# A change to a kernel

A Trainium2 kernel in raw Bass. Each change is traced through the code before it is run; then its result is given, and at the end why.

## The inputs

From the reference program:

~~~python
kernel_name = 'mk_early_fusion_d1_tok_img768_r4_623f56'
~~~

The reference program's inputs, by name, type and shape:

~~~text
x: float32 [32, 3, 112, 112]
txt: float32 [32, 32, 192]
L0_tok_pl_w: float32 [192, 3, 16, 16]
L0_tok_pl_b: float32 [192]
L0_tok_pl_dw: float32 [192, 1, 3, 3]
L0_tok_pl_pw: float32 [192, 192, 1, 1]
L0_tok_pl_pwb: float32 [192]
L0_tok_pg_w1: float32 [192, 768, 1, 1]
L0_tok_pg_b1: float32 [192]
L0_tok_pg_dw: float32 [192, 1, 3, 3]
L0_tok_pg_pw: float32 [192, 192, 1, 1]
L0_tok_pg_pwb: float32 [192]
L0_tok_pg_w2: float32 [192, 192, 1, 1]
L0_tok_pg_b2: float32 [192]
L0_tok_alpha: float32 [1, 192, 1, 1]
L0_tok_f1_dw: float32 [192, 1, 3, 3]
L0_tok_f1_pw: float32 [192, 192, 1, 1]
L0_tok_f1_pwb: float32 [192]
L0_tok_f2_dw: float32 [192, 1, 3, 3]
L0_tok_f2_pw: float32 [192, 192, 1, 1]
L0_tok_f2_pwb: float32 [192]
L0_tok_f3_dw: float32 [192, 1, 3, 3]
L0_tok_f3_pw: float32 [192, 192, 1, 1]
L0_tok_f3_pwb: float32 [192]
L0_tok_ln_g: float32 [192]
L0_tok_ln_b: float32 [192]
L0_tok_cls: float32 [1, 1, 192]
L0_attn_w_norm1: float32 [192]
L0_attn_W_in: float32 [384, 192]
L0_attn_W_gate: float32 [384, 192]
L0_attn_W_xproj: float32 [128, 384]
L0_attn_W_dt: float32 [384, 96]
L0_attn_b_dt: float32 [384]
L0_attn_A_log: float32 [384, 16]
L0_attn_D_skip: float32 [384]
L0_attn_W_out: float32 [192, 384]
L0_attn_w_ffn_norm: float32 [192]
L0_attn_W_up: float32 [512, 192]
L0_attn_W_gate_ffn: float32 [512, 192]
L0_attn_W_down: float32 [192, 512]
L0_ffn_ln1_g: float32 [192]
L0_ffn_ln1_b: float32 [192]
L0_ffn_in_proj_w: float32 [576, 192]
L0_ffn_in_proj_b: float32 [576]
L0_ffn_out_proj_w: float32 [192, 192]
L0_ffn_out_proj_b: float32 [192]
L0_ffn_ln2_g: float32 [192]
L0_ffn_ln2_b: float32 [192]
L0_ffn_router_w: float32 [8, 192]
L0_ffn_router_b: float32 [8]
L0_ffn_w1: float32 [8, 192, 768]
L0_ffn_b1: float32 [8, 768]
L0_ffn_w2: float32 [8, 768, 192]
L0_ffn_b2: float32 [8, 192]
~~~

## The kernel

This version passes the check below. Parts that the changes do not touch are left out, as marked.

~~~python
import itertools
from contextlib import ExitStack
import numpy as np
import concourse.bass as bass
from concourse import mybir
F32 = mybir.dt.float32
BF16 = mybir.dt.bfloat16
I32 = mybir.dt.int32
ALU = mybir.AluOpType
ACT = mybir.ActivationFunctionType
AX = mybir.AxisListType
B = 32
D = 192
HD = D // 2
# ... lines 15 to 17 left out
S = 1 + PATCHES + TXT
# ... lines 19 to 23 left out
    def __init__(self, eng, sem, base=0):
        self.eng, self.sem, self.base, self.n = eng, sem, base, 0
# ... lines 26 to 33 left out
def stack(base, *tensors):
    at = {}
    for name, size in tensors:
        at[name] = base
        base += -(-size // 32) * 32
    return at, base
# ... lines 40 to 42 left out
V_PL_PWB = 84
V_PG_PWB = 86
# ... lines 45 to 54 left out
V_B_DT = 108
# ... lines 56 to 59 left out
V_N = 121
CH = 4
# ... lines 62 to 69 left out
def tokenizer(nc, ctx, at, ps, H, vec, ident, eye, xcol, w_pl, w_pg, had, pw_mix, w96, vecs, pwb_row, lng_row, lnb_row, cls_row, txt):
    if True:
        def sb(name, shape, dt=F32):
            return nc.alloc_sbuf_tensor_at(name, shape, dt, offset=at[name])
        sems = []
        def sem(name):
            sems.append(ctx.enter_context(nc.semaphore(name)))
            return sems[-1]
# ... lines 78 to 252 left out
        def scalar(act, tail):
# ... lines 254 to 291 left out
            for w in range(WAVES):
# ... lines 293 to 305 left out
                if w < CH:
# ... lines 307 to 310 left out
                    for k in range(2):
                        act.activation(L2[:, k, w, :], psA[0:HD, k, 0:NP], ACT.Identity,
                                       bias=vec[0:HD, V_PL_PWB + k:V_PL_PWB + k + 1])
                        i = act.activation(LS[:, k, :], psA[0:HD, k, 0:NP], ACT.Identity,
                                           bias=gate[:, 6 + k:7 + k], scale=gate[:, 2 + k:3 + k])
                    i.then_inc(s_lev, 1)
                    act.wait_ge(s_g, w + 1)
                    for k in range(2):
                        i = act.activation(G2[:, k, :], psB[0:HD, k, 0:NP], ACT.Gelu,
                                           bias=vec[0:HD, V_PG_PWB + k:V_PG_PWB + k + 1])
                    i.then_inc(s_gev, 1)
                    act.wait_ge(s_w2, w + 1)
                    for k in range(2):
                        i = act.activation(TG[:, k, :], psA[0:HD, k, 0:NP], ACT.Identity,
                                           bias=gate[:, 4 + k:5 + k], scale=gate[:, k:k + 1])
# ... lines 326 to 334 left out
                if 0 <= w - 2 < CH:
# ... lines 336 to 339 left out
                    for k in range(2):
                        i = act.activation(R2[:, k, :], psA[0:HD, k, 0:NP], ACT.Relu,
                                           bias=vec[0:HD, V_F2_B + k:V_F2_B + k + 1])
                    i.then_inc(s_r2, 1)
        def vector(v, tail):
# ... lines 345 to 352 left out
            def take_rows(c):
                for n in range(c * IM // 2, (c + 1) * IM // 2):
                    v.wait_ge(s_f[2], n + 1)
                    v.tensor_tensor(T0[:, 2 * n:2 * n + 2, :], f3_bank[n % 3].rearrange("p (j c) -> p j c", j=2),
                                    rows[:, 0:1, :].broadcast_to([PATCHES, 2, D]), ALU.add).then_inc(s_t0, 1)
# ... lines 358 to 365 left out
            def norm_rows(c):
# ... lines 367 to 373 left out
                v.tensor_tensor(t, t, rows[:, 2:3, :].broadcast_to([PATCHES, IM, D]), ALU.add).then_inc(s_t1, 1)
# ... lines 375 to 409 left out
        def gpsimd(g, tail):
# ... lines 411 to 417 left out
            def add_up(k, w):
                n = tiles_before(w, k)
                out = DF[k][:, 1, 0:ROWS, :]
                for t in range(1, 9):
                    if t > 1:
                        g.wait_ge(s_sum, 8 * n + t - 1)
                    g.wait_ge(s_prod, 9 * n + t + 1)
                    a = prod[:, 9 * n % PRODUCTS] if t == 1 else out
                    g.tensor_tensor(out, a, prod[:, (9 * n + t) % PRODUCTS], ALU.add).then_inc(s_sum, 1)
# ... lines 427 to 456 left out
        tok = Stage()
        tok.sync, tok.tensor, tok.scalar, tok.vector, tok.gpsimd, tok.sems = sync, tensor, scalar, vector, gpsimd, sems
        tok.s_out, tok.s_cls, tok.s_t0, tok.s_lr, tok.s_sum, tok.s_dwf, tok.s_t1 = s_out, s_cls, s_t0, s_lr, s_sum, s_dwf, s_t1
        return tok
G = 4
N = G * S
ROUNDS = B // G
INNER = 384
NI = INNER // 128
STATE = 16
FFN = 512
NF = FFN // 128
EXPERTS = 8
TILES = B * S * 2 // 128 + EXPERTS - 1
RW = 208
CAP = -(-B * S // 128) * 128
BUCKET_ROWS = EXPERTS * CAP + 8 * 128
def at_least(eng, sem, value):
    if not isinstance(value, int) or value > 0:
        eng.wait_ge(sem, value)
HEADS = 12
DH = 16
DFF = 768
KF = DFF // 128
U32 = mybir.dt.uint32
GROUPS = ((0, 8), (8, 28), (28, 32))
def attention_front(nc, ctx, at, ps, H, vec, ident, w_qk, w_v, w_ao, w_r, rows_c, cst):
    def sb(name, shape, dt=F32):
        return nc.alloc_sbuf_tensor_at(name, shape, dt, offset=at[name])
    def sem(name):
        return ctx.enter_context(nc.semaphore(name))
# ... lines 488 to 495 left out
    s_w = sem("c_w"); s_cst = sem("c_cst"); s_qb = sem("c_qb"); s_x2 = sem("c_x2s"); s_tr = sem("c_tr"); s_x2T = sem("c_x2T")
# ... lines 497 to 499 left out
    def loads(sp):
        for dst, src in ((wqk, w_qk), (wv, w_v), (wao, w_ao), (wr, w_r), (cs, cst)):
            sp.dma_start(dst[:], src).then_inc(s_w, 16)
        sp.dma_start(bro[:], rows_c.rearrange("(a n) -> a n", a=1).broadcast_to([S, 2 * D + EXPERTS])).then_inc(s_w, 16)
    def fills(g):
        g.memset(nh[:], -0.5).then_inc(s_nh, 1)
        g.memset(V[:], 1.0).then_inc(s_cst, 1)
        g.memset(kB[:], 0.0).then_inc(s_cst, 1)
        g.memset(XS[:], 0.0).then_inc(s_cst, 1)
        g.memset(inc[:], 0.0).then_inc(s_cst, 1)
        g.wait_ge(s_nh, 1)
    def stats(v, own, n):
# ... lines 512 to 519 left out
        v.tensor_scalar(root[:, 1, a:b], mv[:, a:b, 1], 1.0 + 1e-5, 1e-5 * 1e-5, ALU.mult, ALU.add).then_inc(s_var, 1)
# ... lines 521 to 545 left out
    def scale_bias(act):
        act.activation(qb[:], vec[:, V_QB:V_QB + 3], ACT.Copy, scale=0.25).then_inc(s_qb, 1)
        act.wait_ge(s_qb, 1)
    def keep_rows(act, j, place):
        for k in range(2):
            act.wait_ge(s_tr, j * 2 + (k + 1))
            act.activation(x2T[:, k, :], ps[0:HD, place(f"RT{k}"), 0:N], ACT.Identity, bias=vec[0:HD, V_LN1_B + k:V_LN1_B + k + 1],
                           scale=vec[0:HD, V_LN1_G + k:V_LN1_G + k + 1]).then_inc(s_x2T, 1)
# ... lines 554 to 576 left out
    fr.s_w, fr.s_cst, fr.s_x2, fr.s_tr, fr.s_x2T, fr.s_q, fr.s_k, fr.s_qT, fr.s_kT, fr.s_v, fr.s_V, fr.s_r1 = (
        s_w, s_cst, s_x2, s_tr, s_x2T, s_q, s_k, s_qT, s_kT, s_v, s_V, s_r1)
    fr.loads, fr.fills, fr.stats, fr.roots, fr.rows_in, fr.turn, fr.project, fr.values = loads, fills, stats, roots, rows_in, turn, project, values
    fr.scale_bias, fr.keep_rows, fr.keep_queries, fr.keep_keys, fr.keep_values, fr.place = (
        scale_bias, keep_rows, keep_queries, keep_keys, keep_values, lambda name: BANKS[name])
    return fr
def mamba(nc, ctx, block, at, ps, tok, fr, H, vec, ident, w_zg, w_x, w_dt, a_log, w_o, w_ug, w_dn, onehot, b_d, xs):
    if True:
        def sb(name, shape, dt=F32):
# ... lines 586 to 591 stand in the diff
        wo = sb("wo", [128, NI, D]); wug = sb("wug", [HD, 2, 2, FFN]); wdn = sb("wdn", [128, NF, D])
        A = sb("A", [128, NI, STATE])
        oh = sb("oh", [HD, 2 * STATE]); sel = sb("sel", [HD, STATE, 128], BF16)
        zero = sb("b_zero", [128, RW])
        s_w = sem("b_w"); s_wA = sem("b_wA"); s_wo = sem("b_wo"); s_wug = sem("b_wug"); s_cst = sem("b_cst"); s_zero = sem("b_zs"); s_zf = sem("b_zf")
        s_own = sem("b_own"); s_left = sem("b_left"); s_var = sem("b_var"); s_root = sem("b_roots"); s_nh = sem("b_nhs"); nh = sb("b_nh", [S, 2, IM])
        RING = 4
        LONG = 4
# ... lines 600 to 607 stand in the diff
        y = sb("y", [128, NI * N]); x1 = sb("x1", [S, G, D]); hf = sb("hf", [S, G, D]); hfT = sb("hfT", [HD, 2, N])
        th = sb("th", [128, 2, N]); av = sb("av", [128, NF, N])
        ss = sb("b_ss", [S, G]); ms = sb("b_ms", [S, G]); rr = sb("b_rr", [S, G])
        SIDE, SIDE0, BANK_A, BANK_C, BANK_Y = 2, 6, 0, 2, 4
        HALF = NI * N // 2
        GROUP = 4
        s_A = sem("b_A"); s_A2 = sem("b_A2"); s_r1 = sem("b_r1s")
        s_hn = sem("b_hn"); s_tr = sem("b_tr"); s_hT = sem("b_hT"); s_gt = sem("b_gt"); s_zi = sem("b_zi")
        s_sg = sem("b_sg"); s_z = sem("b_z"); s_xp = [sem("b_xp0"), sem("b_xp1")]; s_dtin = sem("b_dtin"); s_hi = sem("b_hi")
# ... lines 617 to 623 stand in the diff
        def f2(t):
            return t.rearrange("p a b -> p (a b)")
        NONE = (None, 2, None, 0, 0)
        SIDE_TILES = [("O0", 0, s_x1, 2, 1), ("O1", 0, s_x1, 2, 2), ("RT0", 1, s_hT, 2, 1), ("RT1", 1, s_hT, 2, 2),
                      ("RG0", 1, s_z, 3, 1), ("RI0", 1, s_z, 3, 1), ("RG1", 1, s_z, 3, 2), ("RI1", 1, s_z, 3, 2),
                      ("RG2", 1, s_z, 3, 3), ("RI2", 1, s_z, 3, 3), ("X1", 1, s_R, 1, 1), ("X0", 1, s_dtin, 1, 1),
# ... lines 630 to 634 left out
        def bank(name):
            return SIDE0 + PLACE[name] % SIDE
        WIDE = {f"{w_}{m}": BANK_Y + (2 * m + k) % 4 for m in range(FFN // 128) for k, w_ in enumerate("GU")}
        WIDE.update(N0=BANK_Y, N1=BANK_Y + 1)
# ... lines 639 to 642 left out
        def program(engine, scan_first, step, pre, post, ending, side_first=False, done=(), late=lambda: None):
# ... lines 644 to 668 left out
        def _(sp):
            def tail(point):
                if point == "stages over":
                    for dst, src in ((wzg, w_zg), (wx, w_x), (wdt, w_dt), (oh, onehot)):
# ... lines 673 to 677 left out
            tok.sync(sp, tail)
            for j in range(ROUNDS):
                par = j % 2
                sp.wait_ge(s_Bs, j + 1)
                if j >= 2:
                    sp.wait_ge(s_bx, (j - 1) * STATE)
                sp.dma_start(b_d[par], Bs[:]).then_inc(s_bd, 16)
                sp.wait_ge(s_bd, 16 * (j + 1))
                for g in range(STATE // GROUP):
# ... lines 687 to 692 stand in the diff
                    sp.wait_ge(s_zero, 1)
                    sp.wait_ge(s_left, 4)
                    for s_ in tok.sems:
                        sp.sem_clear(s_)
                part = BUCKET_ROWS // ROUNDS
                sp.dma_start(xs[j * part:(j + 1) * part, :].rearrange("(n p) c -> p n c", p=128),
                             zero[:].rearrange("p (a c) -> p a c", a=1).broadcast_to([128, part // 128, RW])).then_inc(s_zf, 16)
            sp.wait_ge(s_dt, ROUNDS)
            sp.wait_ge(s_P3, ROUNDS)
# ... lines 702 to 704 stand in the diff
            sp.wait_ge(s_zf, 16 * ROUNDS)
        @block.tensor
        def _(pe):
            def free(name, mine, other):
                n = PLACE[name]
                side = SIDE_TILES[n][1]
                for back in range(1, len(SIDE_TILES) // SIDE + 1):
                    k = n - SIDE * back
                    _, kind, s_free, per, at = SIDE_TILES[k]
                    index = mine if kind == side else other
                    if kind == 2 or index is None:
                        continue
                    if k < 0:
                        index = index - 1
                    if not isinstance(index, int) or index >= 0:
                        pe.wait_ge(s_free, index * per + at)
# ... lines 721 to 728 left out
            def step_size(name, m, j, other):
                free(name, j, other)
                pe.matmul(ps[:, bank(name), 0:N], wdt[:, m * 128:(m + 1) * 128], dtin[:], start=True, stop=True).then_inc(s_dtp, 1)
            def pre(j, par, s, other):
# ... lines 733 to 735 left out
                if s in (3, 4, 5):
                    m = s - 3
                    if m == 0:
                        pe.wait_ge(s_cst, 1)
# ... lines 740 to 760 left out
            def post(p, par, s, other):
                if s in (1, 2):
                    h = s - 1
                    if h == 0:
                        pe.wait_ge(s_y, p + 1)
# ... lines 766 to 788 left out
                if s in (14, 15):
# ... lines 790 to 793 left out
                        free(f"N{h}", p, other)
                    for q in range(2):
                        c = (2 * h + q) * S
                        for k in range(NF):
# ... lines 798 to 808 stand in the diff
                pe.sem_inc(s_left, 1)
                pe.wait_ge(s_cst, 3)
# ... lines 811 to 817 stand in the diff
                    mm = pe.matmul(ps[:, BANK_Y + h, 0:HALF], ident[:], f2(hs[:, s % LONG])[:, h * HALF:(h + 1) * HALF],
# ... lines 819 to 826 stand in the diff
                pe.wait_ge(s_wug, 16)
            EARLY = (2, 3, 4)
            def tail(point):
                for s in EARLY:
# ... lines 831 to 856 left out
            tok.tensor(pe, tail)
            program(pe, first, step, pre, post, ending, side_first=True, done=EARLY, late=late)
        @block.scalar
        def _(act):
# ... lines 861 to 871 stand in the diff
                    if isinstance(j, int) and j == 0:
                        act.wait_ge(s_r1, 1)
                    for q in range(G):
                        h_, b = rows_of(j, q)
                        a = act.activation(hn[:, q, :], h_, ACT.Identity, bias=nb12[:, b], scale=r12[:, b])
                    a.then_inc(s_hn, 1)
                if s == 2:
                    for k in range(2):
                        act.wait_ge(s_tr, j * 2 + (k + 1))
                        act.activation(hT[:, k, :], ps[0:HD, bank(f"RT{k}"), 0:N], ACT.Identity, bias=0.0,
                                       scale=vec[0:HD, V_NORM1 + k:V_NORM1 + k + 1]).then_inc(s_hT, 1)
                if s in (3, 4, 5):
                    m = s - 3
                    act.wait_ge(s_gt, j * 3 + (m + 1))
                    act.activation(sg[:, m, :], ps[:, bank(f"RG{m}"), 0:N], ACT.Tanh, scale=0.5).then_inc(s_sg, 1)
# ... lines 887 to 893 stand in the diff
                if s == 7:
                    act.wait_ge(s_R, j + 1)
# ... lines 896 to 905 stand in the diff
                    act.wait_ge(s_u, j + 1)
                    act.activation(f2(ax[:]), f2(u[:]), ACT.Copy, bias=1.0).then_inc(s_w1, 1)
                    act.wait_ge(s_w1, j * 2 + 1)
                    act.activation(f2(ax[:]), f2(ax[:]), ACT.Copy, bias=-1.0).then_inc(s_w1, 1)
                if s == 11:
                    act.activation(f2(lnw[:]), f2(u[:]), ACT.Ln, bias=1.0).then_inc(s_c1, 1)
                if s == 14:
                    if other is not None:
                        act.wait_ge(s_x1, other * 2 + 2)
                    for q in range(G):
                        h_, b = rows_of(j, q)
                        act.activation(xl[:, par, q, :], h_, ACT.Identity, bias=nb1[:, b], scale=r1[:, b]).then_inc(s_xl, 1)
            def post(p, par, s, other):
                if s in (3, 4):
# ... lines 920 to 923 left out
                    if h == 1:
                        act.wait_ge(s_sq, p * G + G)
                        act.activation(ms[:], ss[:], ACT.Copy, bias=1e-6, scale=1.0 / D).then_inc(s_ms, 1)
# ... lines 927 to 931 left out
                if s == 7:
                    for k in range(2):
                        act.wait_ge(s_tr2, p * 2 + (k + 1))
                        act.activation(hfT[:, k, :], ps[0:HD, bank(f"PT{k}"), 0:N], ACT.Identity, bias=0.0,
                                       scale=vec[0:HD, V_FFN_NORM + k:V_FFN_NORM + k + 1]).then_inc(s_hfT, 1)
# ... lines 937 to 940 left out
            def decays(i, par, t):
                for h, parts in ((0, ((0, 0, G, 0), (1, 0, G // 2, N))), (1, ((1, G // 2, G, 0), (2, 0, G, N // 2)))):
# ... lines 943 to 950 left out
                    a.then_inc(s_ab, 1)
            def first():
                act.sem_inc(s_left, 1)
                act.wait_ge(s_A2, 1)
                act.activation(f2(A[:]), f2(A[:]), ACT.Exp).then_inc(s_A, 1)
                act.wait_ge(s_A, 1)
                act.activation(f2(A[:]), f2(A[:]), ACT.Copy, scale=-1.0).then_inc(s_A, 1)
                act.wait_ge(s_A, 2)
                act.wait_ge(s_cst, 3)
# ... lines 960 to 968 left out
            def ending(last):
# ... lines 970 to 977 left out
                act.wait_ge(fr.s_cst, 4)
# ... lines 979 to 987 left out
        def _(v):
# ... lines 989 to 991 left out
            def chunk_stats(c):
                a = slice(c * IM, (c + 1) * IM)
                v.wait_ge(tok.s_out[c], 16)
# ... lines 995 to 1002 left out
                own.did(v.tensor_scalar(negm[:, a], mv[:, a, 0], -1.0, None, ALU.mult))
                own.need(own.n)
                v.sem_inc(s_var, 1)
            def pre(j, par, s, other):
                if s in (3, 4, 5):
# ... lines 1008 to 1010 left out
                    v.scalar_tensor_tensor(z[:, par, m * N:(m + 1) * N], sg[:, m, :], 1.0, ps[:, bank(f"RI{m}"), 0:N],
                                           ALU.add, ALU.mult).then_inc(s_z, 1)
                if s == 6:
                    x_ = ps[:, bank("X1"), 0:N]
                    v.wait_ge(s_hi, j + 1)
                    v.tensor_tensor(R[:], x_[0:64], P3[0:64, par, :], ALU.subtract).then_inc(s_R, 1)
                if s == 10 and isinstance(j, int) and j == 0:
# ... lines 1018 to 1027 stand in the diff
            def drain(p, par):
                v.wait_ge(s_ys, p * STATE + STATE)
                for h, m, a, b in ((0, 0, 0, N), (0, 1, N, HALF), (1, 1, HALF, 2 * N), (1, 2, 2 * N, 3 * N)):
                    n = v.scalar_tensor_tensor(y[:, a:b], z[:, par, a:b], vec[:, V_DSKIP + m:V_DSKIP + m + 1],
                                               ps[:, BANK_Y + h, a - h * HALF:b - h * HALF], ALU.mult, ALU.add)
                n.then_inc(s_y, 1)
            def post(p, par, s, other):
                if s in (1, 2):
# ... lines 1036 to 1039 left out
                    v.tensor_tensor(x1[:, 2 * h:2 * h + 2, :], xl[:, par, 2 * h:2 * h + 2, :],
                                    ps[0:S, bank(f"O{h}"), 0:2 * D].rearrange("p (j c) -> p j c", j=2), ALU.add).then_inc(s_x1, 1)
                if s in (10, 11, 12, 13):
                    m = s - 10
                    v.wait_ge(s_th, p * 4 + (m + 1))
                    v.scalar_tensor_tensor(th[:, m % 2, :], th[:, m % 2, :], 1.0, ps[:, wide(f"G{m}", p), 0:N], ALU.add, ALU.mult).then_inc(s_tv, 1)
                    v.wait_ge(s_tv, p * 4 + (m + 1))
                    v.wait_ge(s_up, p * 4 + (m + 1))
                    v.scalar_tensor_tensor(av[:, m, :], th[:, m % 2, :], 0.5, ps[:, wide(f"U{m}", p), 0:N], ALU.mult, ALU.mult).then_inc(s_av, 1)
# ... lines 1049 to 1055 left out
            def scan(i, t):
                for h in range(2):
                    v.wait_ge(s_ab, 2 * (i * STATE + t) + (h + 1))
                    if h == 0:
                        v.wait_ge(s_bx, i * STATE + (t + 1))
                        at_least(v, s_ys, i * STATE + (t - LONG + 1))
                    c = slice(h * HALF, (h + 1) * HALF)
                    v.tensor_tensor_scan(f2(hs[:, t % LONG])[:, c], ps[:, BANK_A + h, 0:HALF], f2(Bx[:, t % RING])[:, c],
                                         0.0, ALU.mult, ALU.add).then_inc(s_scan, 1)
            def first():
# ... lines 1066 to 1076 stand in the diff
                    scan(i, s + 1)
            def tail(point):
                if point == "last but one taps":
                    v.wait_ge(tok.s_cls, 32)
                    chunk_stats(0)
                    v.wait_ge(s_w, 64)
                    v.tensor_scalar(wzg[:, :, 0, :], wzg[:, :, 0, :], 0.5, None, ALU.mult).then_inc(s_cst, 1)
                    v.tensor_copy(sel[:], oh[:, STATE:2 * STATE].rearrange("p (s a) -> p s a", a=1).broadcast_to([HD, STATE, 128])).then_inc(s_cst, 1)
                if point == "last wave":
                    v.wait_ge(tok.s_lr, CH)
# ... lines 1087 to 1089 left out
                if point == "last rows":
                    v.wait_ge(tok.s_t0, CH * IM // 2)
                    v.memset(ps[:, BANK_A:BANK_A + 2, :], 0.0).then_inc(s_cst, 1)
# ... lines 1093 to 1097 left out
            v.tensor_scalar(f2(A[:]), f2(A[:]), 80.0, None, ALU.min).then_inc(s_A2, 1)
            for c in range(1, CH):
                chunk_stats(c)
            def ending(last):
# ... lines 1102 to 1109 left out
                v.wait_ge(s_H, 2 * ROUNDS)
# ... lines 1111 to 1119 left out
                v.wait_ge(s_H, 2 * ROUNDS + 2)
                fr.stats(v, own, 2)
                v.wait_ge(fr.s_w, 16 * 6)
                v.wait_ge(fr.s_cst, 4)
# ... lines 1124 to 1126 left out
        def _(g):
            def chunk_roots(c):
# ... lines 1129 to 1132 left out
                g.tensor_tensor(nb[:, :, a], root[:, :, a], negm[:, a].rearrange("p (a b) -> p a b", a=1).broadcast_to([S, 2, IM]),
                                ALU.mult).then_inc(s_r1, 1)
            def pre(j, par, s, other):
                if s == 7:
                    g.wait_ge(s_mid, j + 1)
                    g.tensor_tensor(P3[0:32, par, :], R[0:32, :], Pm[:], ALU.subtract).then_inc(s_P3, 1)
                if s in (10, 11) and isinstance(j, int) and j == 0:
                    return
                if s == 10:
# ... lines 1142 to 1148 stand in the diff
                    g.tensor_tensor(f2(dt[:, par]), f2(ax[:]), f2(lnw[:]), ALU.add).then_inc(s_dt, 1)
                    g.wait_ge(s_dt, j + 1)
                    g.tensor_tensor(f2(dtz[:, par]), f2(dt[:, par]), z[:, par, :], ALU.mult).then_inc(s_dtz, 1)
            def post(p, par, s, other):
                if s == 4:
# ... lines 1154 to 1161 left out
            def inputs(i, par, t):
                if t % GROUP == 0:
                    g.wait_ge(s_Bb[t % STATE // GROUP], (i + t // STATE + 1) * 16)
                at_least(g, s_scan, 2 * (i * STATE + (t - RING + 1)))
# ... lines 1166 to 1168 left out
                g.tensor_tensor(Bx[:, t % RING], dtz[:, p],
                                Bb[:, p, t % STATE, :].rearrange("p (a n) -> p a n", a=1).broadcast_to([128, NI, N]),
                                ALU.mult).then_inc(s_bx, 1)
            def first():
                g.wait_ge(tok.s_dwf[2], CH)
# ... lines 1174 to 1180 stand in the diff
                chunk_roots(0)
            g.memset(nh[:], -0.5).then_inc(s_nh, 1)
            g.wait_ge(s_nh, 1)
            tok.gpsimd(g, tail)
            for c in range(1, CH):
                chunk_roots(c)
            g.memset(zero[:], 0.0).then_inc(s_zero, 1)
            def ending(last):
                g.wait_ge(s_bx, ROUNDS * STATE)
# ... lines 1190 to 1200 left out
def attention(nc, ctx, block, at, ps, fr, left, H, out, xs, W1, W2, te, to, ident, vec, w1d, w2d):
    if True:
        def sb(name, shape, dt=F32):
            return nc.alloc_sbuf_tensor_at(name, shape, dt, offset=at[name])
        def sem(name):
            return ctx.enter_context(nc.semaphore(name))
        mv, r1, r12, nh, wqk, wv, wao, wr, bro, cs = fr.mv, fr.r1, fr.r12, fr.nh, fr.wqk, fr.wv, fr.wao, fr.wr, fr.bro, fr.cs
        kB, V, XS, inc, turned, x2, x2T, qT = fr.kB, fr.V, fr.XS, fr.inc, fr.turned, fr.x2, fr.x2T, fr.qT
        s_w, s_cst, s_x2, s_tr, s_x2T, s_q, s_k, s_qT, s_kT, s_v, s_V, s_r1 = (
# ... lines 1210 to 1234 left out
        SIDE_TILES = [("RT0", FRONT, s_x2T, 2, 1), ("RT1", FRONT, s_x2T, 2, 2), ("NT0", NEWS, s_xnT, 2, 1), ("NT1", NEWS, s_xnT, 2, 2),
# ... lines 1236 to 1239 left out
        def bank(name):
            return SIDE0 + PLACE[name] % 2
# ... lines 1242 to 1248 left out
        def program(engine, step, front, norm=lambda p, par, q: None, route=lambda i, par, q: None, early=lambda i, par, q: None):
# ... lines 1250 to 1261 left out
        def _(sp):
            sp.wait_ge(left.s_H, 2 * ROUNDS + 2)
# ... lines 1264 to 1271 left out
            sp.wait_ge(s_H0, 16 * ROUNDS)
        @block.tensor
        def _(pe):
            pe.wait_ge(s_cst, 4)
            pe.wait_ge(s_V, 2)
            pe.wait_ge(left.s_H, 2 * ROUNDS + 2)
# ... lines 1278 to 1385 left out
        def _(act):
# ... lines 1387 to 1394 left out
            def route(i, par, q):
                if q == 0 and is_round(i - 2):
                    for k in range(2):
                        act.wait_ge(s_nt, (i - 2) * 2 + (k + 1))
                        act.activation(xnT[:, k, :], ps[0:HD, bank(f"NT{k}"), 0:N], ACT.Identity,
                                       bias=vec[0:HD, V_LN2_B + k:V_LN2_B + k + 1],
                                       scale=vec[0:HD, V_LN2_G + k:V_LN2_G + k + 1]).then_inc(s_xnT, 1)
# ... lines 1402 to 1607 left out
def experts(nc, at, out, W1, W2, te, to, ident, vec, xs, b2d):
    with ExitStack() as ctx:
        def sb(name, shape, dt=F32):
            return nc.alloc_sbuf_tensor_at(name, shape, dt, offset=at[name])
        def sem(name):
            return ctx.enter_context(nc.semaphore(name))
        xg = sb("xg", [128, 2, RW]); xT = sb("xT", [HD + 1, 2, 2, 128]); hb = sb("hb", [128, 2, DFF])
        hT = sb("hT_", [128, 2, KF, 128]); yb = sb("yb", [128, 2, D]); yt = sb("yt", [128, 2, D]); b2 = sb("b2", [128, EXPERTS, D])
        tail = sb("tail", [128, 4, EXPERTS + 1]); dest = sb("dest", [128, 2], U32)
        ps = ctx.enter_context(nc.psum_tensor("e_ps", [128, 8, BANK], F32))
        s_xg = [sem("e_xg0"), sem("e_xg1")]; s_b2 = sem("e_b2")
        s_cst = sem("e_cst"); s_tx = sem("e_tx"); s_xT = sem("e_xT"); s_h = sem("e_h"); s_ge = sem("e_ge"); s_cp = sem("e_cp")
# ... lines 1620 to 1651 left out
        def _(pe):
            pe.wait_ge(s_cst, 1)
# ... lines 1654 to 1678 left out
            def down(j, p, e, between):
# ... lines 1680 to 1686 left out
                mm.then_inc(s_y, 1)
# ... lines 1688 to 1707 left out
        def _(act):
            act.dma_start(b2[:], b2d.rearrange("(a e) d -> a e d", a=1).broadcast_to([128, EXPERTS, D])).then_inc(s_b2, 16)
            act.wait_ge(s_cst, 1)
            def affine(j, p):
                act.wait_ge(s_tx, j + 1)
                for k in range(2):
                    a = act.activation(xT[0:HD, p, k, :], ps[0:HD, 0, k * 128:(k + 1) * 128], ACT.Identity,
                                       bias=vec[0:HD, V_LN2_B + k:V_LN2_B + k + 1], scale=vec[0:HD, V_LN2_G + k:V_LN2_G + k + 1])
# ... lines 1716 to 1730 left out
        def _(v):
            v.memset(xT[HD:HD + 1], 1.0).then_inc(s_cst, 1)
# ... lines 1733 to 1739 left out
            def step(j, p4):
                p = p4 % 2
                e_out = expert(j - 1) if is_tile(j - 1) else None
                if is_tile(j):
                    v.wait_ge(s_ht, j + 1)
                    v.tensor_copy(hT[:, p].rearrange("p (a k) n -> p a (k n)", a=2), ps[:, 5:7, 0:384]).then_inc(s_hT, 1)
# ... lines 1746 to 1749 left out
                if is_tile(j - 1):
                    t = (p4 + 3) % 4
                    v.wait_ge(s_y, j)
# ... lines 1753 to 1758 left out
                    v.tensor_scalar(yt[:, 1 - p, :], yb[:, 1 - p, :], tail[:, t, bass.ds(e_out, 1)], None, ALU.mult).then_inc(s_yt, 1)
# ... lines 1760 to 1799 left out
def _layout(x):
# ... lines 1801 to 1844 left out
    before = np.triu(np.ones((s, s), f32), 1)
    keep = np.ones((8, 5), f32)
    keep[:, 0] = 0
    wide = lambda v: np.broadcast_to(v.reshape(1, -1), (s, v.size))
# ... lines 1849 to 1852 left out
def places(base):
    F, NS = 4, 3 * N * 4
    shared, base = stack(-(-base // 32) * 32, ("vec", V_N * F), ("b_id", 128 * F), ("te", (TILES + 1) * F),
                         ("to", (TILES + 1) * F))
    pad, half = (CH * PADC + 2 * EDGE) * F, NP * 2 * F
    dense = 2 * IM * ROW * GRID * F
    early, over = stack(base, ("wp", 6 * D * F), ("hd", 2 * PIX * F), ("wc", KT * 2 * D * F), ("pwm", 3 * D * F), ("xc", 2 * KT * NP * F),
                        ("D1", 3 * IM * ROW * GRID * F), ("LS", half), ("G2", half), ("TG", half), ("PF0", 2 * pad), ("PF1", 2 * pad))
# ... lines 1861 to 1870 stand in the diff
    more, top = stack(late["L2"], ("z", 2 * NS), ("P3", 2 * N * 2), ("Pm", N * 2), ("A", NI * STATE * F), ("wo", NI * D * F), ("wdn", NF * D * F))
    assert top <= late["prod"]
    rest, top = stack(late["prod"], ("dt", 2 * NS), ("dtz", 2 * NS), ("xl", 2 * G * D * F))
    assert top <= late["DF0"]
    states, top = stack(top, ("hs", 4 * NS))
    assert top <= late["rows"]
    post, top = stack(top, ("y", NS), ("x1", G * D * F), ("hf", G * D * F), ("hfT", 2 * N * F), ("th", 2 * N * F), ("av", NF * N * F),
                      ("wug", 4 * FFN * F), ("b_zero", RW * F), ("b_ss", G * F), ("b_ms", G * F), ("b_rr", G * F))
    assert top <= end
    stats, _ = stack(end, ("b_st", IM * 6 * F), ("b_mv", B * 2 * F), ("b_root", 2 * B * F), ("b_nb", 2 * B * F), ("b_negm", B * F),
                     ("b_nh", 2 * IM * F))
    small = G * F
    table = G * EXPERTS * F
    front, top = stack(base, ("wqk", 12 * 128 * F), ("wv", 2 * D * F), ("wao", 2 * D * F), ("wr", 2 * EXPERTS * F),
# ... lines 1885 to 1888 left out
    routing, top = stack(top, ("c_x", 2 * D * F), ("ao", 2 * D * F), ("aoT", 4 * S * F), ("XN", 2 * G * D * F),
                         *((name, table) for name in ("c_L", "c_eq", "c_t", "c_l2", "c_sel0", "c_sel1", "c_gt0", "c_gt1", "c_sl")),
                         *((name, small) for name in ("c_ms", "c_rr", "c_m0", "c_m1", "c_it", "c_d", "c_e2", "c_gs0", "c_gs1")),
                         ("c_st", G * 6 * F), ("c_mg", G * 2 * F), ("c_sf", 2 * G * F), ("c_slot", 4 * G * F), ("c_ni", EXPERTS * F),
                         ("c_nt", EXPERTS * F), ("c_ct", EXPERTS * F), ("c_hop", EXPERTS * F), ("c_tf", (TILES + 1) * F),
                         ("mx", 2 * HEADS * F), ("rc", 2 * HEADS * F), ("Mx", EXPERTS * (G + 1) * F))
    top = max(top, first["Bb"])
    heads, top = stack(top, ("c_inc", EXPERTS * (G + 1) * F), ("kB", 24 * N * F), ("XS", 2 * G * RW * F))
    assert top <= scan["Bx"]
    heads2, top = stack(top, ("E", 2 * HEADS * S * F), ("PT", 2 * HEADS * S * F))
    w_experts, end = stack(top, ("W1", 2 * EXPERTS * DFF * F), ("W2", KF * EXPERTS * D * F))
    tiles, top = stack(base, ("xg", 2 * RW * F), ("xT", 4 * 128 * F), ("hb", 2 * DFF * F), ("hT_", 2 * KF * 128 * F), ("yb", 2 * D * F),
                       ("yt", 2 * D * F), ("b2", EXPERTS * D * F), ("tail", 4 * (EXPERTS + 1) * F), ("dest", 2 * F))
    assert top <= w_experts["W1"]
    at = {}
    for part in (shared, early, late, first, scan, more, rest, states, post, stats, front, routing, heads, heads2, w_experts, tiles):
        at.update(part)
# ... lines 1906 to 1912 stand in the diff
            at = places(nc.sbuf_base)
            vec = nc.alloc_sbuf_tensor_at("vec", [128, V_N], F32, offset=at["vec"])
            ident = nc.alloc_sbuf_tensor_at("b_id", [128, 128], F32, offset=at["b_id"])
            tok = tokenizer(nc, tok_ctx, at, ps, H, vec, ident, io["eye"], io["xcol"], io["w_pl"], io["w_pg"], io["had"], io["pw_mix"],
                            io["w96"], io["vecs"], io["pwb_row"], io["lng_row"], io["lnb_row"], io["cls_row"], io["txt"])
            fr = attention_front(nc, ctx, at, ps, H, vec, ident, io["w_qk"], io["w_v"], io["w_ao"], io["w_r"], io["rows_c"], io["cst"])
            block = ctx.enter_context(nc.Block())
            left = mamba(nc, ctx, block, at, ps, tok, fr, H, vec, ident, io["w_zg"], io["w_x"], io["w_dt"], io["a_log"], io["w_o"],
                         io["w_ug"], io["w_dn"], io["onehot"], b_d, xs)
# ... lines 1922 to 1925 left out
            to = nc.alloc_sbuf_tensor_at("to", [1, TILES + 1], I32, offset=at["to"])
            attention(nc, ctx, block, at, ps, fr, left, H, io["out"], xs, W1, W2, te, to, ident, vec, io["w1d"], io["w2d"])
        experts(nc, at, io["out"], W1, W2, te, to, ident, vec, xs, io["b2d"])
def kernel(**inputs):
# ... lines 1930 to 1933 left out
    io = {name: nc.dram_tensor(f"in_{name}", a.shape, mybir.dt.from_np(a.dtype), kind="ExternalInput").ap()
          for name, a in arrays.items()}
    io["out"] = nc.dram_tensor("out_0", (128 + B * S, D), F32, kind="ExternalOutput").ap()
# ... lines 1937 to 1939 left out
~~~

## The check

Each version is built for the chip and then run in the instruction-level simulator with its race detector on. The run must end, and the outputs must be finite and agree with the reference within bounds. A version can fail by a data race, a semaphore race, a deadlock, NaN or inf, wrong values, a read of memory that it has not written, or a refusal by the build. The simulator fills memory that was never written with NaN and refuses most reads of bytes that still belong to an earlier tile.

## Change 1, to the kernel above

~~~diff
--- before.py
+++ after.py
@@ -586,6 +586,9 @@
             return nc.alloc_sbuf_tensor_at(name, shape, dt, offset=at[name])
         def sem(name):
             return ctx.enter_context(nc.semaphore(name))
+        POOLED = (1, 3, 5)
+        SPREAD = [s for s in range(STATE) if s not in POOLED]
+        NP_, NS_ = len(POOLED), len(SPREAD)
         mv = sb("b_mv", [S, B, 2]); root = sb("b_root", [S, 2, B]); nb = sb("b_nb", [S, 2, B]); negm = sb("b_negm", [S, B])
         st = sb("b_st", [S, IM, 6]); r1, r12, nb1, nb12 = root[:, 0, :], root[:, 1, :], nb[:, 0, :], nb[:, 1, :]
         wzg = sb("wzg", [HD, 2, 2, INNER]); wx = sb("wx", [128, NI, 192]); wdt = sb("wdt", [HD, INNER])
@@ -600,8 +603,8 @@
         AHEAD = 3
         xl = sb("xl", [S, 2, G, D]); hn = sb("hn", [S, G, D]); hT = sb("hT", [HD, 2, N])
         sg = sb("sg", [128, NI, N]); z = sb("z", [128, 2, NI * N]); dtin = sb("dtin", [HD, N])
-        P3 = sb("P3", [HD, 2, N], BF16); Pm = sb("Pm", [32, N], BF16); R = sb("R", [64, N]); Bs = sb("Bs", [STATE, N])
-        rl = sb("rl", [128, NI, N]); ax = sb("ax", [128, NI, N]); u = sb("u", [128, NI, N]); lnw = sb("lnw", [128, NI, N])
+        P3 = sb("P3", [HD, 2, N], BF16); Pm = sb("Pm", [32, N], BF16); R = sb("R", [64, N]); Bs = sb("Bs", [2 * STATE, N])
+        Cb = sb("Cb", [128, len(POOLED), N]); ax = sb("ax", [128, NI, N]); u = sb("u", [128, NI, N]); lnw = sb("lnw", [128, NI, N])
         dt = sb("dt", [128, 2, NI, N]); dtz = sb("dtz", [128, 2, NI, N])
         Bb = sb("Bb", [128, 2, STATE, N]); Bx = sb("Bx", [128, RING, NI, N])
         hs = sb("hs", [128, LONG, NI, N])
@@ -617,7 +620,7 @@
         s_Bs = sem("b_Bs"); s_bd = sem("b_bd"); s_Bb = [sem(f"b_Bb{g}") for g in range(STATE // GROUP)]
         s_R = sem("b_Rs"); s_mid = sem("b_mid"); s_P3 = sem("b_P3"); s_dtp = sem("b_dtp"); s_xd = sem("b_xd"); s_u = sem("b_u")
         s_w1 = sem("b_w1"); s_c1 = sem("b_c1"); s_sp = sem("b_sp"); s_dt = sem("b_dt"); s_dtz = sem("b_dtz"); s_pc = sem("b_pc")
-        s_ab = sem("b_ab"); s_bx = sem("b_bx"); s_scan = sem("b_scan"); s_hc = sem("b_hc"); s_ys = sem("b_ys"); s_y = sem("b_y")
+        s_ab = sem("b_ab"); s_bx = sem("b_bx"); s_scan = sem("b_scan"); s_hc = sem("b_hc"); s_hp = sem("b_hp"); s_Cb = sem("b_Cb"); s_ys = sem("b_ys"); s_y = sem("b_y")
         s_o = sem("b_o"); s_x1 = sem("b_x1"); s_sq = sem("b_sqs"); s_ms = sem("b_mss"); s_rr = sem("b_rr2"); s_hf = sem("b_hf"); s_tr2 = sem("b_tr2")
         s_hfT = sem("b_hfT"); s_g = sem("b_g"); s_up = sem("b_up"); s_th = sem("b_th"); s_tv = sem("b_tv"); s_av = sem("b_av"); s_dn = sem("b_dn")
         s_H = sem("b_H"); s_xl = sem("b_xl"); s_add = sem("b_add")
@@ -687,6 +690,11 @@
                     rows = slice(g * GROUP, (g + 1) * GROUP)
                     sp.dma_start(Bb[:, par, rows, :],
                                  b_d[par, rows, :].rearrange("(a s) n -> a s n", a=1).broadcast_to([128, GROUP, N])).then_inc(s_Bb[g], 16)
+                sp.wait_ge(s_cst, 2)
+                if j > 0:
+                    sp.wait_ge(s_hp, j * NP_)
+                sp.dma_start(Cb[:], b_d[par, STATE + POOLED[0]:STATE + POOLED[-1] + 1:2, :].rearrange("(a s) n -> a s n", a=1)
+                             .broadcast_to([128, NP_, N])).then_inc(s_Cb, 16)
                 if j == 0:
                     sp.wait_ge(tok.s_out[CH - 1], 16)
                     sp.dma_start(wug[:], w_ug).then_inc(s_wug, 16)
@@ -702,6 +710,7 @@
             fr.loads(sp)
             for g in range(STATE // GROUP):
                 sp.wait_ge(s_Bb[g], 16 * ROUNDS)
+            sp.wait_ge(s_Cb, 16 * ROUNDS)
             sp.wait_ge(s_zf, 16 * ROUNDS)
         @block.tensor
         def _(pe):
@@ -798,11 +807,11 @@
                             mm = pe.matmul(ps[0:S, wide(f"N{h}", p), q * D:(q + 1) * D], av[:, k, c:c + S], wdn[:, k, :],
                                            start=k == 0, stop=k == NF - 1)
                     mm.then_inc(s_dn, 1)
-            def spread_c(i, par, t):
-                at_least(pe, s_hc, i * STATE + t - 1)
-                if t % STATE == 0:
-                    pe.wait_ge(s_P3, i + t // STATE + 1)
-                pe.matmul(ps[:, BANK_C + t % 2, 0:N], sel[:, t % STATE, :], P3[:, (par + t // STATE) % 2, :],
+            def spread_c(i, par, n):
+                at_least(pe, s_hc, i * NS_ + n - 1)
+                if n % NS_ == 0:
+                    pe.wait_ge(s_P3, i + n // NS_ + 1)
+                pe.matmul(ps[:, BANK_C + (par * NS_ + n) % 2, 0:N], sel[:, SPREAD[n % NS_], :], P3[:, (par + n // NS_) % 2, :],
                           start=True, stop=True).then_inc(s_pc, 1)
             def first():
                 pe.wait_ge(tok.s_t0, CH * IM // 2)
@@ -811,7 +820,10 @@
                 spread_c(0, 0, 0)
                 spread_c(0, 0, 1)
             def add_y(i, s):
-                pe.wait_ge(s_hc, i * STATE + (s + 1))
+                if s in POOLED:
+                    pe.wait_ge(s_hp, i * NP_ + POOLED.index(s) + 1)
+                else:
+                    pe.wait_ge(s_hc, i * NS_ + SPREAD.index(s) + 1)
                 if s == 0:
                     at_least(pe, s_y, i)
                 for h in range(2):
@@ -819,8 +831,13 @@
                                    start=s == 0, stop=s == STATE - 1)
                 mm.then_inc(s_ys, 1)
             def step(i, par, s, last):
-                if not last or s + 2 < STATE:
-                    spread_c(i, par, s + 2)
+                if s in POOLED:
+                    return
+                n = SPREAD.index(s)
+                if not last or n + 2 < NS_:
+                    spread_c(i, par, n + 2)
+                if s - 1 in POOLED:
+                    add_y(i, s - 1)
                 add_y(i, s)
             def late():
                 pe.wait_ge(s_wo, 32)
@@ -861,11 +878,11 @@
             def rows_of(j, q):
                 b = bass.ds(j * G + q, 1)
                 return H[:, b, :].rearrange("p a c -> p (a c)"), b
-            def softplus_in(j, m):
+            def softplus_in(j, par, m):
                 if isinstance(j, int) and j == 0 and m == 0:
-                    act.wait_ge(s_cst, 2)
+                    act.wait_ge(tok.s_sum, 8 * 3 * CH)
                 act.wait_ge(s_dtp, j * 3 + (m + 1))
-                act.activation(rl[:, m, :], ps[:, bank(f"D{m}"), 0:N], ACT.Relu, bias=vec[:, V_B_DT + m:V_B_DT + m + 1])
+                act.activation(dt[:, par, m, :], ps[:, bank(f"D{m}"), 0:N], ACT.Relu, bias=vec[:, V_B_DT + m:V_B_DT + m + 1])
                 act.activation(ax[:, m, :], ps[:, bank(f"D{m}"), 0:N], ACT.Abs, bias=vec[:, V_B_DT + m:V_B_DT + m + 1]).then_inc(s_xd, 1)
             def pre(j, par, s, other):
                 if s == 0:
@@ -887,7 +904,7 @@
                 if s == 6:
                     act.wait_ge(s_xp[1], j + 1)
                     at_least(act, s_bd, j * 16)
-                    act.activation(Bs[:], ps[0:STATE, bank("X1"), 0:N], ACT.Copy).then_inc(s_Bs, 1)
+                    act.activation(Bs[:], ps[0:2 * STATE, bank("X1"), 0:N], ACT.Copy).then_inc(s_Bs, 1)
                     act.activation(P3[:, par, :], ps[0:HD, bank("X1"), 0:N], ACT.Copy).then_inc(s_hi, 1)
                     act.wait_ge(s_xp[0], j + 1)
                     act.activation(dtin[:], ps[0:HD, bank("X0"), 0:N], ACT.Copy).then_inc(s_dtin, 1)
@@ -896,10 +913,10 @@
                     act.activation(P3[32:64, par, :], R[32:64, :], ACT.Copy)
                     act.activation(Pm[:], R[0:32, :], ACT.Copy).then_inc(s_mid, 1)
                 if s == 8:
-                    softplus_in(j, 0)
-                    softplus_in(j, 1)
+                    softplus_in(j, par, 0)
+                    softplus_in(j, par, 1)
                 if s == 9:
-                    softplus_in(j, 2)
+                    softplus_in(j, par, 2)
                     act.wait_ge(s_xd, j * 3 + 3)
                     act.activation(f2(u[:]), f2(ax[:]), ACT.Exp, scale=-1.0).then_inc(s_u, 1)
                 if s == 10:
@@ -1018,10 +1035,9 @@
                     v.wait_ge(s_w1, 2)
                     v.tensor_tensor(f2(ax[:]), f2(u[:]), f2(ax[:]), ALU.subtract).then_inc(s_sp, 1)
                     v.wait_ge(s_sp, 1)
-                    v.tensor_tensor(f2(ax[:]), f2(ax[:]), f2(rl[:]), ALU.add).then_inc(s_sp, 1)
+                    v.tensor_tensor(f2(ax[:]), f2(ax[:]), f2(dt[:, par]), ALU.add).then_inc(s_sp, 1)
                     v.wait_ge(s_sp, 2)
                     v.wait_ge(s_c1, 1)
-                    v.wait_ge(tok.s_sum, 8 * 3 * CH)
                     v.tensor_tensor(f2(dt[:, par]), f2(ax[:]), f2(lnw[:]), ALU.add).then_inc(s_dt, 1)
                     v.wait_ge(s_dt, 1)
                     v.tensor_tensor(f2(dtz[:, par]), f2(dt[:, par]), z[:, par, :], ALU.mult).then_inc(s_dtz, 1)
@@ -1066,11 +1082,13 @@
                 v.sem_inc(s_left, 1)
                 scan(0, 0)
             def step(i, par, s, last):
-                v.wait_ge(s_scan, 2 * (i * STATE + s) + 2)
-                v.wait_ge(s_pc, i * STATE + (s + 1))
-                v.tensor_tensor(hs[:, s % LONG], hs[:, s % LONG],
-                                ps[:, BANK_C + s % 2, 0:N].rearrange("p (a n) -> p a n", a=1).broadcast_to([128, NI, N]),
-                                ALU.mult).then_inc(s_hc, 1)
+                if s not in POOLED:
+                    n = SPREAD.index(s)
+                    v.wait_ge(s_scan, 2 * (i * STATE + s) + 2)
+                    v.wait_ge(s_pc, i * NS_ + (n + 1))
+                    v.tensor_tensor(hs[:, s % LONG], hs[:, s % LONG],
+                                    ps[:, BANK_C + (par * NS_ + n) % 2, 0:N].rearrange("p (a n) -> p a n", a=1).broadcast_to([128, NI, N]),
+                                    ALU.mult).then_inc(s_hc, 1)
                 if s == 0 and (not isinstance(i, int) or i > 0):
                     drain(i - 1, 1 - par)
                 if not last or s + 1 < STATE:
@@ -1142,7 +1160,7 @@
                     g.wait_ge(s_w1, j * 2 + 2)
                     g.tensor_tensor(f2(ax[:]), f2(u[:]), f2(ax[:]), ALU.subtract).then_inc(s_sp, 1)
                     g.wait_ge(s_sp, j * 2 + 1)
-                    g.tensor_tensor(f2(ax[:]), f2(ax[:]), f2(rl[:]), ALU.add).then_inc(s_sp, 1)
+                    g.tensor_tensor(f2(ax[:]), f2(ax[:]), f2(dt[:, par]), ALU.add).then_inc(s_sp, 1)
                 if s == 11:
                     g.wait_ge(s_c1, j + 1)
                     g.wait_ge(s_sp, j * 2 + 2)
@@ -1174,7 +1192,16 @@
                 g.sem_inc(s_left, 1)
                 for t in range(AHEAD):
                     inputs(0, 0, t)
+            def times_c(i, s):
+                c = POOLED.index(s)
+                if c == 0:
+                    g.wait_ge(s_Cb, i * 16 + 16)
+                g.wait_ge(s_scan, 2 * (i * STATE + s) + 2)
+                g.tensor_tensor(hs[:, s % LONG], hs[:, s % LONG],
+                                Cb[:, c, :].rearrange("p (a n) -> p a n", a=1).broadcast_to([128, NI, N]), ALU.mult).then_inc(s_hp, 1)
             def step(i, par, s, last):
+                if s in POOLED:
+                    times_c(i, s)
                 if not last or s + AHEAD < STATE:
                     inputs(i, par, s + AHEAD)
             def tail(point):
@@ -1861,10 +1888,10 @@
     late, end = stack(over, ("PF2", 2 * pad), ("L2", CH * half), ("R2", half), ("prod", PRODUCTS * ROWS * GRID * F), ("DF0", dense),
                       ("DF1", dense), ("DF2", dense), ("wf", 8 * D * F), ("rows", 3 * D * F), ("gate", 8 * F), ("st", IM * 6 * F),
                       ("mv", B * 2 * F), ("ve", B * F), ("rs", B * F), ("nh", B * F), ("P1", 3 * pad))
-    first, top = stack(base, ("rl", NS), ("ax", NS), ("u", NS), ("lnw", NS), ("hn", G * D * F), ("hT", 2 * N * F), ("sg", NS),
+    first, top = stack(base, ("Cb", NS), ("ax", NS), ("u", NS), ("lnw", NS), ("hn", G * D * F), ("hT", 2 * N * F), ("sg", NS),
                        ("dtin", N * F), ("R", N * F), ("Bs", N * F), ("wzg", 4 * INNER * F), ("wx", NI * 192 * F), ("wdt", INNER * F),
                        ("sel", STATE * 128 * 2), ("Bb", 2 * STATE * N * F))
-    first["oh"] = first["rl"]
+    first["oh"] = first["Cb"]
     assert top <= late["L2"] and first["Bb"] < early["PF0"]
     scan, top = stack(top, ("Bx", 4 * NS))
     assert top <= late["L2"]
@@ -1906,7 +1933,7 @@
     return at
 def program(nc, io):
     xs = nc.dram_tensor("buckets", (BUCKET_ROWS, RW), F32, kind="Internal").ap()
-    b_d = nc.dram_tensor("b_rows", (2, STATE, N), F32, kind="Internal").ap()
+    b_d = nc.dram_tensor("b_rows", (2, 2 * STATE, N), F32, kind="Internal").ap()
     with nc.sbuf_tensor("H", [S, B, D], F32) as H:
         with ExitStack() as ctx, ExitStack() as tok_ctx:
             ps = ctx.enter_context(nc.psum_tensor("ps", [128, 8, BANK], F32))
~~~

### Trace

1. The diff, hunk by hunk.
 - Names: POOLED = (1,3,5), SPREAD = the other 13 states, NP_ = 3, NS_ = 13.
 - Buffers: `Bs` goes from 16 to 32 partitions. `rl` is dropped and `Cb` [128,3,N] is new.
 - Semaphores: `s_hp` and `s_Cb` are new.
 - sync: a per-round `Cb` load from `b_d`, and a final `s_Cb` wait.
 - tensor: `spread_c` counts 13 per round, `add_y` chooses `s_hp` or `s_hc`, and pooled states are added one step late.
 - scalar: the Relu goes to `dt[:, par]`, the wait on `s_cst` becomes `tok.s_sum`, and `Bs` copies 32 rows.
 - vector: the sum reads `dt`, the `tok.s_sum` wait is gone, and multiplies for pooled states are skipped.
 - gpsimd: the sum reads `dt`, and `times_c` is new.
 - layout: `Cb` takes `rl`'s place, `oh` aliases `Cb`, and `b_d` has 32 rows.

2. Spread counts. SPREAD = [0,2,4,6,7,...,15]. Spread number g = 13i+n goes to bank 2 + (13·par+n)%2. With par = i%2 this is the parity of g, so banks alternate across rounds too. The wait `s_hc >= i*NS_ + n - 1` is g-1, meaning multiply g-2 is done, the last reader of that bank. At s=14, n=11, spread 13 takes SPREAD[0], the other `P3` half and `s_P3 >= i+2`. In the last round n+2<13 stops it. The banks are ordered.

3. Could the late `add_y` deadlock? At s=2 the tensor engine issues spread 3 (needs `s_hc` 2, the multiplies of states 0 and 2), then y1 (`s_hp` 1), then y2. The vector's scan of t=5 at step 4 needs `s_ys` >= 2, that is y0 and y1, which step 2 gives. t=7 needs y3 from step 4, and t=9 needs y5 from step 6. `times_c(i,1)` needs scan 1, issued at vector step 0, whose `Bx` came from AHEAD. Nothing circular appears, and y stays in order 0 to 15 with start at 0 and stop at 15.

4. `hs` hazards. Pool multiplies slot s%4 after both halves of scan s (`2*(i*STATE + s) + 2`). The tensor engine reads it after `s_hp`. The slot is rewritten only after `s_ys`. The operands are all fp32 in SBUF, which is legal on GpSimd.

5. Relu in `dt[:, par]`. For j=0, `dt` lies on `prod`, and scalar waits `tok.s_sum` for 8*3*CH before the first Relu. The vector's later `dt` write comes after `s_c1` and `s_w1` from that same engine, so the dropped vector wait is inherited. For later j the earlier readers of that half are round j-2. Scalar's own decays precede the `s_ab` increments, and Pool's `dtz` product the `s_bx` increments, that led through scan and `add_y` to the `s_dtp` now awaited. Pool reads the Relu result after `s_w1` j*2+2, which follows `s_xd` 3j+3. This is ordered.

6. `b_d` reuse. Round j rewrites `b_d[par]` after `s_bx >= (j-1)*16`. Pool's last inputs of round j-2 come after its `times_c(j-2,1)`, which waited `s_Cb >= (j-1)*16`. So the `Cb` load of round j-2 has read its rows. The slice 17:22:2 gives rows 17, 19, 21, three rows for NP_. That rows 16 to 31 of X1 hold C fits the 32-row blocks of `R`, `Pm` and `P3`; the weight layout itself is left out.

7. `Cb` overwritten between rounds, and `oh`. Round j's load waits `s_hp >= 3j`, so all of the earlier round's products are finished. For j=0, `s_cst >= 2` covers the copy out of `oh`. Since HALF = 1.5·N must fit one 512-value bank, 12N is at most 4092 bytes, so `Cb` sits inside the old `wp` (4608 bytes). The readers of `wp` are in lines left out.

8. Who else owns `Cb`'s address later? `first` is `stack(base, ("Cb", NS), ...)`. The attention front is `front, top = stack(base, ("wqk", 12 * 128 * F), ...)`. `base` is not reassigned between them (`early, over`, `late, end`, `first, top` all leave it), so `wqk` begins at the very offset of `Cb` and its 6144 bytes cover all 12N of it.
 `wqk` is written by `fr.loads(sp)`, whose first transfer is `sp.dma_start(dst[:], src)` with dst = wqk. Before it, sync executes `sp.wait_ge(s_dt, ROUNDS)` and `sp.wait_ge(s_P3, ROUNDS)`. The listing numbers place these at lines 700 and 701 and the diff places `fr.loads(sp)` at 702, so nothing stands between.

9. Does either wait cover the life of `Cb`? `rl` was dead once `s_dt` reached 8, since its last reader was the sum before dt. `Cb` is not dead. `s_dt` = 8 comes from `pre(7)` at s=11, run alongside scan round 6 (the pipeline that puts round j's pre under scan j-1). Pool reads `Cb` for round 7 in `times_c(7, 1)`, `(7, 3)` and `(7, 5)`, after `s_dt` = 8, because the scans of round 7 need `dtz` of round 7. No `s_hp >= 24` wait exists on sync. The only one in the loop is `s_hp >= 21` at j=7.

10. The load into `Cb` itself for j=7 is also open. It is issued in the loop with `s_Cb`, and `sp.wait_ge(s_Cb, 16 * ROUNDS)` stands after `fr.loads(sp)`. The DMA page of the Trainium skill says DMAs through the same engine or queue are not ordered in their writes; only the completion semaphore orders them. So two DMA writes into the same bytes, and Pool's reads of those bytes, are unordered with the `wqk` write. `Bb` escapes because `heads` starts at `max(top, first["Bb"])`; no such guard exists for `Cb`.

11. Weighing. The bank arithmetic, the delayed adds, the Relu moved into `dt` and the `b_d` reuse all hold. The `wqk` load landing on `Cb` while the last round still needs it is independent of input data, and no semaphore orders it on any schedule. With likely timing it would also put weights in place of C for states 1, 3, 5 of round 7 and give wrong values, but the race detector should report the unordered access first. The forecast is a data race on the SBUF bytes shared by `Cb` and `wqk`.

Verdict before the run: it fails with a data race (chance of passing: 4 in 100).

### Result

The version failed with a data race.

~~~text
RaceCondition: Single-core race (core 0)
WRITE(wqk_82) without proper synchronization with prior op WRITE(Cb_123) that updates b_Cb to 128, but this WRITE only waited on b_Cb >= 112. Both are SDMA packets (numbered per (queue, engine) ring, over the whole run, in the order their producers registered them): prior is packets on HWDGE queue of SP (qSPDynamicHW) engines 0,1,2,3,4,5,6,7,8,9,10,11,12,13,14,15 (#76 on engine 0); current is packets on HWDGE queue of SP (qSPDynamicHW) engines 0,1,2,3,4,5,6,7,8,9,10,11,12,13,14,15 (#78 on engine 0): the two DMAs spray these bytes over their engines differently (or the simulator does not know w [cut]
Prior Instruction I-311 :  SP DMACopy wait:S[b_hp]>=21 out=[dt.float32@Cb_123_set:[[984, 128], [328, 3], [1, 328]]] in=[dt.float32@b_rows_set+16072:[[0, 128], [656, 3], [1, 328]]] queue=qSPDynamicHW mode=Copy oob_is_err=True cce_op=AluOpType.bypass single_packet=False ant_dge_precooked=True  update:S[b_Cb]+=16
Current Instruction I-315 :  SP DMACopy wait:S[b_P3]>=8 out=[dt.float32@wqk_82_set:[[1536, 96], [1, 1536]]] in=[dt.float32@in_w_qk_set:[[1536, 96], [1, 1536]]] queue=qSPDynamicHW mode=Copy oob_is_err=True cce_op=AluOpType.bypass single_packet=False ant_dge_precooked=True  update:S[c_w]+=16
~~~

## Trying a fix

Steps 8 to 10 found this fault: I-315 is the `wqk` load, waiting `b_P3 >= 8`; I-311 is round 7's `Cb` load, taking `b_Cb` to 128. `b_hp >= 21` orders only through 112. Sync needs `s_hp` 24 before `fr.loads(sp)`, covering that write and Pool's reads.

~~~diff
--- before.py
+++ after.py
@@ -708,4 +708,5 @@
             sp.wait_ge(s_dt, ROUNDS)
             sp.wait_ge(s_P3, ROUNDS)
+            sp.wait_ge(s_hp, NP_ * ROUNDS)
             fr.loads(sp)
             for g in range(STATE // GROUP):
~~~

Pool's 24th product follows its wait for `s_Cb` 128, so `s_hp` 24 orders both the load and all reads of `Cb` before `wqk`. Round 7 needs none of these late weights in the printed lines, so a deadlock is unlikely. The remaining risk is a fault that the stop hid: the last round's scan, or values if rows 16 to 31 of X1 are not C, since that weight layout is left out. Chance of passing: 87 in 100.

The patched version passed the check.

The pass confirms that the new order of `Cb` and `wqk` satisfies the race detector without a deadlock, and that the values agree; the patched version was not run on a chip. The patch cures the fault. It gives up overlap of the front's loads with the last round until Pool's third product of round 7. Placing `wqk` clear of `Cb` in `places` is another place to mend, untested.

## Why change 1 failed

The rule is the DMA page's in the Trainium skill: DMAs on the same queue are not ordered in their writes; a wait that follows the first one's full completion count orders them.

In the kernel before the change `rl` held that address. Its last reader was the sum ahead of `dt`, so `s_dt >= ROUNDS` protected it. A chip could be harmed: Pool needs `Cb` in round 7, and weights could replace C.

The trace in hindsight. The forecast was right. Steps 8 to 10 decided it: the shared offset, the missing wait for 24 on `s_hp`, and the `s_Cb` wait behind the loads. The message names step 10's write pair; step 9's Pool reads form a second race, not run by itself. The patched version closes both with its one wait on `s_hp`.

Step 10 is false in "`Bb` escapes because `heads` starts at `max(top, first["Bb"])`". That only starts `heads` at or above `Bb`. `Bb` begins 43392 bytes past `base`, while `wqk`, `wv`, `wao` and `wr` end at 9280; the places of `bro` and `cs` are left out.

Step 5 leaned on left-out decays, step 6 on the weight layout, step 9 on the left-out `program`. Step 7 left the readers of `wp` open; the patched version passes with that placement unchanged.

To carry over. When a new buffer takes a dead one's address, list every later tensor stacked from the same base. Check that each write to it is ordered after the new buffer's last load and last reader, since the old waits may cover only the old buffer's life.
